# A change to a kernel

A Trainium2 kernel in Tile. Each change is traced through the code before it is run; then its result is given, and at the end why.

## The inputs

From the reference program:

~~~python
kernel_name = 'mk_seq_postln_d1_jaxref_r8_d602ba'
_drawn_inputs = setup_inputs
def setup_inputs(seed: int=0):
    np.random.seed(seed)
    _w = jnp.asarray
    def _L0_attn_setup():
        import jax, jax.numpy as jnp
        import numpy as np
        DIM = 128
        N_HEADS = 16
        B, T = (2, 256)
        key = jax.random.key(seed)
        ks = jax.random.split(key, 9)
        s = 1.0 / np.sqrt(DIM)
        return {'x': jax.random.normal(ks[0], (B, T, DIM), dtype=jnp.float32), 'Wq': jax.random.normal(ks[1], (DIM, DIM), dtype=jnp.float32) * s, 'bq': jnp.zeros((DIM,), dtype=jnp.float32), 'Wk': jax.random.normal(ks[2], (DIM, DIM), dtype=jnp.float32) * s, 'bk': jnp.zeros((DIM,), dtype=jnp.float32), 'Wv': jax.random.normal(ks[3], (DIM, DIM), dtype=jnp.float32) * s, 'bv': jnp.zeros((DIM,), dtype=jnp.float32), 'Wo': jax.random.normal(ks[4], (DIM, DIM), dtype=jnp.float32) * s, 'bo': jnp.zeros((DIM,), dtype=jnp.float32)}
    _L0_attn_in = _L0_attn_setup()
    def _L0_ffn_setup():
        import jax, jax.numpy as jnp
        import numpy as np
        B, S, D, E, F = (2, 128, 128, 14, 256)
        key = jax.random.key(seed)
        k0, k1, k2, k3 = jax.random.split(key, 4)
        h = jax.random.normal(k0, (B, S, D), jnp.float32)
        gate_w = jax.random.normal(k1, (E, D), jnp.float32) * 0.02
        w1 = jax.random.normal(k2, (E, D, F), jnp.float32) * (1.0 / np.sqrt(D).astype(np.float32))
        b1 = jnp.zeros((E, F), jnp.float32)
        w2 = jax.random.normal(k3, (E, F, D), jnp.float32) * (1.0 / np.sqrt(F).astype(np.float32))
        b2 = jnp.zeros((E, D), jnp.float32)
        return {'h': h, 'gate_w': gate_w, 'w1': w1, 'b1': b1, 'w2': w2, 'b2': b2}
    _L0_ffn_in = _L0_ffn_setup()
    _d = {'L0_attn_x': _L0_attn_in['x'], 'L0_attn_Wq': _L0_attn_in['Wq'], 'L0_attn_bq': _L0_attn_in['bq'], 'L0_attn_Wk': _L0_attn_in['Wk'], 'L0_attn_bk': _L0_attn_in['bk'], 'L0_attn_Wv': _L0_attn_in['Wv'], 'L0_attn_bv': _L0_attn_in['bv'], 'L0_attn_Wo': _L0_attn_in['Wo'], 'L0_attn_bo': _L0_attn_in['bo'], 'L0_ffn_gate_w': _L0_ffn_in['gate_w'], 'L0_ffn_w1': _L0_ffn_in['w1'], 'L0_ffn_b1': _L0_ffn_in['b1'], 'L0_ffn_w2': _L0_ffn_in['w2'], 'L0_ffn_b2': _L0_ffn_in['b2']}
    _x0 = _d['L0_attn_x']
    _d['L0_attn_x'] = jax.random.normal(jax.random.fold_in(jax.random.key(seed), 1), (8, 512, 128), dtype=_x0.dtype)
    del _x0
    return _d
def setup_inputs(seed=0):
    import zlib
    import numpy as np
    out = dict(_drawn_inputs(seed))
    spreads = {'L0_attn_bq': (0.0, 0.63),
     'L0_attn_bk': (0.0, 0.8),
     'L0_attn_bv': (0.0, 0.1),
     'L0_attn_bo': (0.0, 0.1),
     'L0_ffn_b1': (0.0, 0.348),
     'L0_ffn_b2': (0.0, 0.1)}
    factors = {}
    for name, (base, spread) in spreads.items():
        noise = np.random.default_rng([zlib.crc32(name.encode()), seed]).standard_normal(out[name].shape)
        drawn = base * np.exp(spread * noise) if base else spread * noise
        out[name] = jnp.asarray(drawn.astype(out[name].dtype))
    for name, factor in factors.items():
        out[name] = (out[name] * factor).astype(out[name].dtype)
    return out
~~~

## The kernel

This version passes the check below. Parts that the changes do not touch are left out, as marked.

~~~python
from contextlib import ExitStack
import concourse.bass as bass
import concourse.tile as tile
from concourse import mybir
from concourse.masks import make_identity
from concourse._compat import with_exitstack
FP = mybir.dt.float32
AF = mybir.ActivationFunctionType
ALU = mybir.AluOpType
AX = mybir.AxisListType
BF = mybir.dt.bfloat16
I32 = mybir.dt.int32
P = 128
HEADS = 16
HD = 8
HS = 32
GH = P // HS
NG = HEADS // GH
PC = 3
KR = PC * PC * HD
KS = KR + PC
RING = 6
LAG = 12
LN_EPS = 1e-5
CLIP = 100.0
NEG = -1.0e30
LOWEST = -3.0e38
BIG = 1.0e6
ROUND = 12582912.0
SB = 2
# ... lines 31 to 49 left out
):
    nc = tc.nc
    B, T, D = x.shape
    E, _, F = w1.shape
    NQ = T // P
    NT = B * NQ
    NFC = F // P
    SCALE = 1.0 / float(D) ** 0.5
    N = B * T
    CAP = N + SB * P
    PW = D + 2
    WW = F + NFC * D + NFC
    BT = SB * P
    EARLY = -(-(2 * (B - 2) * T - E * (BT - 1)) // BT)
    TILES = (2 * N - EARLY * BT + E * (P - 1)) // P
    PAIRS = (TILES - E) // 2
    SINGLES = TILES - 2 * PAIRS
    BLOCKS = [(0, n, SB) for n in range(EARLY)]
# ... lines 68 to 70 left out
    NBLK = len(BLOCKS)
    NU = B * NG
    const = ctx.enter_context(tc.tile_pool(name="const", bufs=1))
    x_v = x.rearrange("b (t p) d -> p (b t) d", p=P)
    out_v = out.rearrange("b (t p) d -> p (b t) d", p=P)
    wnat = const.tile([P, 4, D], FP, tag="wnat", name="wnat")
    for i, w in enumerate((wq, wk, wv, wo)):
        nc.scalar.dma_start(wnat[:, i, :], w)
    x_sb = const.tile([P, NT, D], FP, tag="x_sb", name="x_sb")
    for b in range(B):
        nc.sync.dma_start(x_sb[:, b * NQ : (b + 1) * NQ, :], x_v[:, b * NQ : (b + 1) * NQ, :])
    ident = const.tile([P, P], FP, tag="ident", name="ident")
    make_identity(nc, ident)
    bias_q = const.tile([P, 1], FP, tag="bias_q", name="bias_q")
    bias_k = const.tile([P, 1], FP, tag="bias_k", name="bias_k")
# ... lines 86 to 90 left out
    bv_bc = const.tile([P, D], FP, tag="bv_bc", name="bv_bc")
    bo_bc = const.tile([P, D], FP, tag="bo_bc", name="bo_bc")
    nc.scalar.dma_start(bv_bc, bv.partition_broadcast(P))
    nc.scalar.dma_start(bo_bc, bo.partition_broadcast(P))
    gate_nat = const.tile([E, D], FP, tag="gate_nat", name="gate_nat")
    nc.scalar.dma_start(gate_nat, gate_w)
    b1_nat = const.tile([E * NFC, P], FP, tag="b1_nat", name="b1_nat")
    nc.scalar.dma_start(b1_nat, b1.rearrange("e (c f) -> (e c) f", f=P))
    b2_blk = const.tile([P, NQ, D], FP, tag="b2_blk", name="b2_blk")
# ... lines 100 to 102 left out
    causal_bf = const.tile([P, 2, P], BF, tag="causal_bf", name="causal_bf")
# ... lines 104 to 113 left out
    ident_bf = const.tile([P, P], BF, tag="ident_bf", name="ident_bf")
    make_identity(nc, ident_bf)
    rank = const.tile([P, E], FP, tag="rank", name="rank")
    for e in range(E):
        nc.gpsimd.memset(rank[:, e : e + 1], float(E - e))
    before_bf = const.tile([P, P], BF, tag="before_bf", name="before_bf")
# ... lines 120 to 129 left out
    ones_bf = const.tile([P, P], BF, tag="ones_bf", name="ones_bf")
    nc.gpsimd.memset(ones_bf, 1.0)
    ones = const.tile([P, P], FP, tag="ones", name="ones")
    nc.gpsimd.memset(ones, 1.0)
    power = const.tile([P, NQ], FP, tag="power", name="power")
    nc.gpsimd.memset(power, -0.5)
    def counting(name, shape, pattern, base, mult):
        raw = const.tile([P] + shape, I32, tag=f"{name}_i", name=f"{name}_i")
        nc.gpsimd.iota(raw, pattern=pattern, base=base, channel_multiplier=mult)
        dst = const.tile([P] + shape, FP, tag=name, name=name)
        nc.vector.tensor_copy(dst, raw)
        return dst
    row = counting("row", [1], [[0, 1]], 0, 1)
    base_e = counting("base_e", [E], [[CAP, E]], 0, 0)
    base_w = counting("base_w", [E], [[WW, E]], 0, 0)
    ids = counting("ids", [2, NT], [[N, 2], [P, NT]], 0, 1)
    place = const.tile([P, E], FP, tag="place", name="place")
    nc.vector.tensor_copy(place, base_e)
    wqT = const.tile([P, D], FP, tag="wqT", name="wqT")
    wkT = const.tile([P, D], FP, tag="wkT", name="wkT")
    DE = D + E
    wvX = const.tile([P, DE], FP, tag="wvX", name="wvX")
    woX = const.tile([P, DE], FP, tag="woX", name="woX")
    wvT, woT = wvX[:, 0:D], woX[:, 0:D]
    gate_sum = const.tile([P, E], FP, tag="gate_sum", name="gate_sum")
    gate_bias = const.tile([P, E], FP, tag="gate_bias", name="gate_bias")
    gateT = wvX[:, D:]
    b1T = const.tile([P, E * NFC], FP, tag="b1T", name="b1T")
    v_aug, qr, kr = [], [], []
    for i in range(2):
        va = const.tile([P, NQ, HEADS, HS], FP, tag=f"v_aug{i}", name=f"v_aug{i}")
# ... lines 161 to 163 left out
    minus = const.tile([PC, GH, T], BF, tag="minus", name="minus")
    nc.vector.memset(minus, -1.0)
    ring = const.tile([P, RING, 2, GH, T], BF, tag="ring", name="ring")
    for i in range(RING):
        at = (i - NU % RING) % RING
        qr.append(ring[0:KS, at, 0])
        kr.append(ring[0:KS, at, 1])
        nc.scalar.dma_start(kr[i][KR:KS], minus)
    WR = ring.rearrange("p i s j t -> p (i s j t)").bitcast(FP)
    y_sb = const.tile([P, NT, PW], FP, tag="y_sb", name="y_sb")
    nc.gpsimd.tensor_copy(y_sb[:, :, D + 1], ids[:, 0, :])
    stats = const.tile([P, NT, 2], FP, tag="stats", name="stats")
    w_all = const.tile([P, NT, HS], FP, tag="w_all", name="w_all")
    nc.gpsimd.memset(w_all, 0.0)
    def layernorm_stats(pool, src, t):
        st = pool.tile([P, nc.vector.BN_STATS_DIM], FP, tag="bn", name=f"bn_{t}", bufs=4)
        nc.vector.bn_stats(st, src)
        nc.vector.bn_aggr(stats[:, t, :], st)
    def layernorm_scale(pool, c, n):
        ts = slice(c * NQ, (c + 1) * NQ)
        rstd = pool.tile([P, NQ], FP, tag="rstd", name=f"rstd_{n}_{c}")
        shift = pool.tile([P, NQ], FP, tag="shift", name=f"shift_{n}_{c}")
        nc.gpsimd.tensor_scalar(rstd, stats[:, ts, 1], LN_EPS, 1.0, ALU.add, ALU.mult)
        nc.gpsimd.tensor_tensor(rstd, rstd, power, ALU.pow)
        nc.gpsimd.tensor_tensor(shift, stats[:, ts, 0], rstd, ALU.mult)
        nc.gpsimd.tensor_scalar(shift, shift, -1.0, 0.0, ALU.mult, ALU.add)
        return rstd, shift
    dram = ctx.enter_context(tc.tile_pool(name="dram", bufs=1, space=bass.MemoryType.DRAM))
    XS = dram.tile([E * CAP, PW], FP, tag="XS", name="XS")
    OS = dram.tile([2 * N, D], FP, tag="OS", name="OS")
    scatters = {}
    plan = ctx.enter_context(tc.tile_pool(name="plan", bufs=1))
    into = ctx.enter_context(tc.tile_pool(name="into", bufs=6))
    def scatter(key, dst, idx, src, bound):
        inst = nc.gpsimd.indirect_dma_start(
            dst,
            bass.IndirectOffsetOnAxis(ap=idx, axis=0),
            src,
            None,
            bounds_check=bound,
            oob_is_err=False,
        )
        tc.declare_no_dep(inst.ins, group=key, reason="no two of them write the same row")
        tc.add_to_no_dep_group(key, inst.ins)
        scatters.setdefault(key, []).append(inst.ins)
        return inst
    def after_scatters(inst, those):
        for s in those:
            tc.add_manual_dep(
                inst.ins,
                s.name,
                mybir.DependencyInfo(mybir.DependencyClass.Sync, mybir.DependencyReason.DATA),
                reason="reads what they wrote",
            )
    UN = 5
    BSTEP = NG * UN
    with tc.tile_pool(name="work", bufs=2) as work, tc.tile_pool(
        name="scratch", bufs=2, space=bass.MemoryType.DRAM
    ) as scratch, tc.tile_pool(
        name="ps_m", bufs=2, space=bass.MemoryType.PSUM
    ) as ps_m, ExitStack() as inner, tc.manual_schedule():
        probs = inner.enter_context(tc.tile_pool(name="probs", bufs=6))
        ps_u = inner.enter_context(
            tc.tile_pool(name="ps_u", bufs=3, space=bass.MemoryType.PSUM)
        )
        def bank(name, dt=FP):
            return ps_m.tile([P, 2048 // mybir.dt.size(dt)], dt, tag="bank", name=name)
        def unit(name):
            return ps_u.tile([P, 2, T], FP, tag="unit", name=name)
        wt = bank("wt")
        for i in range(4):
            nc.tensor.transpose(wt[:, i * P : (i + 1) * P], wnat[:, i, :], ident)
        for i, dst in enumerate((wqT, wkT)):
            nc.vector.tensor_copy(
                dst.rearrange("p (g d j) -> p g d j", j=GH, d=HD),
                wt[:, i * P : (i + 1) * P].rearrange("p (g j d) -> p g d j", j=GH, d=HD),
            )
        for i, dst in ((2, wvT), (3, woT)):
            nc.vector.tensor_copy(dst, wt[:, i * P : (i + 1) * P])
        gt = bank("gt")
        nc.tensor.transpose(gt[:, 0:E], gate_nat, ident[:E, :E])
        nc.vector.tensor_copy(gateT, gt[:, 0:E])
        bo_t = bank("bo_t")
        nc.tensor.transpose(bo_t[:, 0:P], bv_bc, ident)
        bvT = work.tile([P, T], FP, tag="num", name="bvT")[:, 0:P]
        nc.vector.tensor_copy(bvT, bo_t[:, 0:P])
        nc.tensor.matmul(bo_t[:, P : 2 * P], bvT, woT, start=True, stop=True)
        nc.vector.tensor_tensor(bo_bc, bo_bc, bo_t[:, P : 2 * P], ALU.add)
        nc.tensor.transpose(bo_t[:, 2 * P : 3 * P], bo_bc, ident)
        boT = work.tile([P, T], FP, tag="num", name="boT")[:, 0:P]
        nc.vector.tensor_copy(boT, bo_t[:, 2 * P : 3 * P])
        gp = bank("gp")
        for i, w in enumerate((wnat[:, 3, :], boT, ones)):
            nc.tensor.matmul(gp[:, i * P : i * P + E], w, gateT, start=True, stop=True)
        for i, dst in enumerate((woX[:, D:], gate_bias, gate_sum)):
            nc.vector.tensor_copy(dst, gp[:, i * P : i * P + E])
        bt = bank("bt")
        nc.tensor.transpose(bt[:, 0 : E * NFC], b1_nat, ident[: E * NFC, : E * NFC])
        nc.vector.tensor_copy(b1T, bt[:, 0 : E * NFC])
        jobs = {}
        def at(step, fn, *args):
            jobs.setdefault(step, []).append((fn, args))
        xTs, attns, pieces = {}, {}, {}
        def load_xT(b):
            tp = bank(f"xt_{b}")
            for t in range(NQ):
                nc.tensor.transpose(tp[:, t * P : (t + 1) * P], x_sb[:, b * NQ + t, :], ident)
            xTs[b] = work.tile([P, T], FP, tag="xT", name=f"xT_{b}")
            nc.scalar.copy(xTs[b], tp)
        xgs, lgs = {}, {}
        def wide_bank(name):
            ps = bank(name)
            return ps[:, 0 : 2 * DE].rearrange("p (t w) -> p t w", w=DE)
        def values(b):
            xgs[b] = work.tile([P, NQ, E], FP, tag="xg", name=f"xg_{b}", bufs=4)
            for half in range(2):
                vp = wide_bank(f"v_{b}_{half}")
                ts = slice(2 * half, 2 * half + 2)
                for t in range(2):
                    nc.tensor.matmul(
                        vp[:, t, :],
                        xTs[b][:, (2 * half + t) * P : (2 * half + t + 1) * P],
                        wvX,
                        start=True,
                        stop=True,
                    )
                nc.scalar.copy(
# ... lines 291 to 297 left out
        def split(step, b, w, bias, nm):
            ps = bank(f"{nm}_{b}")
            nc.tensor.matmul(ps, w, xTs[b], start=True, stop=True)
            pc = work.tile([P, PC, T], BF, tag=f"{nm}pc", name=f"{nm}pc_{b}", bufs=1)
            nc.scalar.activation(pc[:, 0, :], ps, AF.Identity, bias=bias)
            rest = work.tile([P, T], FP, tag=f"{nm}rest", name=f"{nm}rest_{b}", bufs=1)
# ... lines 304 to 306 left out
            sc = scratch.tile([NG * HD, PC, GH, T], BF, tag=f"{nm}sc", name=f"{nm}sc_{b}")
            pieces[nm, b] = sc
            def store(cs):
                for c in cs:
                    nc.sync.dma_start(sc[:, c].rearrange("d j t -> d j t"), pc[:, c, :])
            def others():
                nc.scalar.copy(pc[:, 1, :], rest)
                nc.vector.tensor_tensor(pc[:, 2, :], rest, pc[:, 1, :], ALU.subtract)
            if step < 0:
                others()
                store(range(PC))
            else:
                at(step + 1, others)
                at(step + 1, store, (0,))
                at(step + 2, store, (1, 2))
        def load_rows(u):
            b, g = divmod(u, NG)
            q, k = (
                pieces[nm, b][g * HD : (g + 1) * HD].rearrange("d c j t -> d c (j t)")
# ... lines 326 to 339 left out
        def scores(ps, col, u, j, qb, first):
            W = (qb + 1) * P
            nc.tensor.matmul(
                ps[:, col : col + W],
                qr[u % RING][0:KR, j, qb * P : (qb + 1) * P],
                kr[u % RING][0:KR, j, :W],
                start=first,
                stop=False,
                skip_group_check=True,
            )
        def mask(out, n):
            nc.tensor.matmul(
                out,
                ident_bf,
                causal_bf[:, 0:n, :],
                start=False,
                stop=True,
                skip_group_check=True,
            )
        def front(u, i):
            if i == 0:
                marks[u] = work.tile([P, GH, 8], FP, tag="mx", name=f"mx_{u}")
            mx = marks[u]
            ps = unit(f"f_{u}_{i}")
            for half in range(2):
                bk = ps[:, half, :]
                if i == 0:
                    for s in range(2):
                        scores(bk, s * 2 * P, u, 2 * half + s, 1, s == 0)
                    mask(bk.rearrange("p (s k) -> p s k", s=2)[:, :, P:], 2)
                elif i < 3:
                    j = 2 * (i - 1) + half
                    scores(bk, 0, u, j, 2, True)
                    scores(bk, 3 * P, u, j, 0, False)
                    mask(bk[:, 2 * P :].rearrange("p (s k) -> p s k", s=2), 2)
                else:
                    scores(bk, 0, u, 2 * (i - 3) + half, 3, True)
                    mask(bk[:, 3 * P :].unsqueeze(1), 1)
            if i == 0:
                nc.vector.reduce_max(
                    mx[:, :, 5], ps.rearrange("p b (s k) -> p (b s) k", s=2), axis=AX.X
                )
            elif i < 3:
                j = 2 * (i - 1)
                nc.vector.reduce_max(
                    mx[:, j : j + 2, 1:5],
                    ps.rearrange("p b (s k) -> p b s k", k=P),
                    axis=AX.X,
                )
            else:
                j = 2 * (i - 3)
                nc.vector.reduce_max(mx[:, j : j + 2, 7], ps, axis=AX.X)
            if i == 2:
                nc.vector.reduce_max(mx[:, :, 6], mx[:, :, 1:4], axis=AX.X)
        def shift_pieces(u):
            mx = marks.pop(u)[:, :, 4:8]
            mp = work.tile([P, PC, GH, NQ], BF, tag="mp", name=f"mp_{u}")
            rest = work.tile([P, GH, NQ], FP, tag="mrest", name=f"mrest_{u}")
            nc.gpsimd.tensor_copy(mp[:, 0], mx)
            nc.gpsimd.tensor_tensor(rest, mx, mp[:, 0], ALU.subtract)
            nc.gpsimd.tensor_copy(mp[:, 1], rest)
            nc.gpsimd.tensor_tensor(mp[:, 2], rest, mp[:, 1], ALU.subtract)
            marks[u] = mp
        def shift_rows(u):
            mp = marks.pop(u)
            n = PC * NQ * GH
            tp = bank(f"mt_{u}", BF)
            nc.tensor.transpose(tp[:n, :P], mp.rearrange("p c j q -> p (c j q)"), ident_bf)
            mt = work.tile([n, P], BF, tag="mt", name=f"mt_{u}")
            nc.scalar.copy(mt, tp[:n, :P])
            nc.sync.dma_start(
                qr[u % RING][KR:KS].rearrange("c j (q t) -> c (j q) t", t=P),
                mt,
            )
        avs, pts, outs, sums = {}, {}, {}, {}
        QUICK = B - 2
        PLAN = (12, 13, 14, 15, 16, 16, 20)
        def shifted(ps, col, u, j, kb, first):
            W = T - kb * P
            nc.tensor.matmul(
                ps[:, col : col + W],
                kr[u % RING][:, j, kb * P : (kb + 1) * P],
                qr[u % RING][:, j, kb * P :],
                start=first,
                stop=True,
                skip_group_check=True,
            )
        def select(pt, view, n):
            nc.gpsimd.affine_select(
                out=view,
                in_=view,
                pattern=[[0, k] for k in n] + [[1, P]],
                compare_op=ALU.is_ge,
                fill=0.0,
                base=0,
                channel_multiplier=-1,
            )
        def back(u, i):
            ps = unit(f"b_{u}_{i}")
            for half in range(2):
                bk = ps[:, half, :]
                if i < 2:
                    shifted(bk, 0, u, 2 * i + half, 0, True)
                elif i < 4:
                    j = 2 * (i - 2) + half
                    shifted(bk, 0, u, j, 1, True)
                    shifted(bk, 3 * P, u, j, 3, False)
                else:
                    for s in range(2):
                        shifted(bk, s * 2 * P, u, 2 * half + s, 2, s == 0)
            pt = probs.tile([P, 2, T], FP, tag="pt", name=f"pt_{u}_{i}")
            nc.scalar.activation(pt, ps, AF.Exp, scale=SCALE)
            if i < 2:
                select(pt, pt[:, :, 0:P], (2,))
            elif i < 4:
                for c in (0, 3):
                    select(pt, pt[:, :, c * P : (c + 1) * P], (2,))
            else:
                select(pt, pt.rearrange("p b (s k) -> p (b s) k", s=2)[:, :, 0:P], (4,))
            pts[u, i] = pt
        def product(u, kb):
            b, g = divmod(u, NG)
            if kb == 0:
                avs[u] = bank(f"av_{u}")
            W = T - kb * P
            for j in range(GH):
                if kb == 2:
                    p = pts[u, 4][:, j // 2, j % 2 * 2 * P :][:, :W]
                else:
                    first = 0 if kb == 0 else 2
                    p = pts[u, first + j // 2][:, j % 2, (3 * P if kb == 3 else 0) :][:, :W]
                nc.tensor.matmul(
                    avs[u][HS * j : HS * (j + 1), kb * P :],
                    v_aug[b % 2][:, kb, g * GH + j, :],
# ... lines 474 to 477 left out
        def evacuate(u):
            outs[u] = work.tile([P, T], FP, tag="oT", name=f"oT_{u}", bufs=3)
            nc.scalar.copy(outs[u], avs.pop(u))
            b, g = divmod(u, NG)
            if b < QUICK:
                if g == 0:
                    sums[b] = scratch.tile([NG, P, T], FP, tag="osc", name=f"osc_{b}")
                nc.sync.dma_start(sums[b][g], outs.pop(u))
        RW = HEADS * T // P
        def divisors(b):
            sc = sums[b].rearrange("g (j s) t -> (g j) s t", s=HS)
            den = work.tile([P, RW], FP, tag="den", name=f"den_{b}")
            for i in range(P // RW):
                rows = slice(i * HEADS // 2, (i + 1) * HEADS // 2)
                nc.sync.dma_start(
                    den[i * RW : (i + 1) * RW, :],
                    sc[rows, HD, :].rearrange("h (c t) -> h c t", t=RW),
                )
            num = work.tile([P, T], FP, tag="num", name=f"num_{b}")
            nc.sync.dma_start(num, sc[:, 0:HD, :])
            outs["n", b] = num, den
        def invert(b):
            num, den = outs["n", b]
            nc.vector.reciprocal(den, den)
            rd = scratch.tile([HEADS, T], FP, tag="rd", name=f"rd_{b}")
            nc.sync.dma_start(rd.rearrange("h (c t) -> (h c) t", t=RW), den)
            rec = work.tile([P, T], FP, tag="recT", name=f"recT_{b}", bufs=1)
            nc.sync.dma_start(rec, rd.unsqueeze(1).to_broadcast([HEADS, HD, T]))
            outs["n", b] = num, rec
        def multiply(b):
            num, rec = outs.pop(("n", b))
            eng = nc.gpsimd if b < B - 3 else nc.vector
            eng.tensor_tensor(num, num, rec, ALU.mult)
            outs["a", b] = num, outs.pop(("x", b))
        def divide(u):
            b, g = divmod(u, NG)
            oT = outs.pop(u)
            tr = bank(f"tr_{u}")
            for qb in range(NQ):
                nc.tensor.transpose(
                    tr[:, qb * P : (qb + 1) * P], oT[:, qb * P : (qb + 1) * P], ident
                )
            tr_v = tr.rearrange("p (q j s) -> p q j s", j=GH, s=HS)
            rec = work.tile([P, NQ, GH, 1], FP, tag="rec", name=f"rec_{u}")
            nc.vector.reciprocal(rec, tr_v[:, :, :, HD : HD + 1])
            if g == 0:
                attns[b] = work.tile(
                    [P, NQ, NG, GH, HD], FP, tag="attn", name=f"attn_{b}", bufs=1
                )
            nc.vector.tensor_tensor(
                attns[b][:, :, g],
                tr_v[:, :, :, 0:HD],
                rec.to_broadcast([P, NQ, GH, HD]),
                ALU.mult,
            )
        def project(b):
            attn = attns.pop(b)
            tp = bank(f"at_{b}")
            for qb in range(NQ):
                nc.tensor.transpose(
                    tp[:, qb * P : (qb + 1) * P],
                    attn[:, qb].rearrange("p g j d -> p (g j d)"),
                    ident,
                )
            aT = work.tile([P, T], FP, tag="aT", name=f"aT_{b}", bufs=1)
            nc.scalar.copy(aT, tp)
            outs["a", b] = aT, outs.pop(("x", b))
        def add_bias(b):
            xb = work.tile([P, NQ, D], FP, tag="xb", name=f"xb_{b}")
            nc.gpsimd.tensor_tensor(
                xb,
                x_sb[:, b * NQ : (b + 1) * NQ, :],
                bo_bc.unsqueeze(1).to_broadcast([P, NQ, D]),
                ALU.add,
            )
            outs["x", b] = xb
        def residual(b):
            aT, xb = outs.pop(("a", b))
            lgs[b] = work.tile([P, NQ, E], FP, tag="lg", name=f"lg_{b}")
            xg = xgs.pop(b)
            for half in range(2):
                op = wide_bank(f"op_{b}_{half}")
                ts = slice(2 * half, 2 * half + 2)
                for t in range(2):
                    nc.tensor.matmul(
                        op[:, t, :],
                        aT[:, (2 * half + t) * P : (2 * half + t + 1) * P],
                        woX,
                        start=True,
                        stop=True,
                    )
                nc.vector.tensor_tensor(
                    y_sb[:, b * NQ + 2 * half : b * NQ + 2 * half + 2, 0:D],
                    op[:, :, 0:D],
                    xb[:, ts, :],
                    ALU.add,
                )
                nc.vector.tensor_tensor(lgs[b][:, ts, :], op[:, :, D:], xg[:, ts, :], ALU.add)
        def statistics(b, blocks):
            for qb in blocks:
                layernorm_stats(work, y_sb[:, b * NQ + qb, 0:D], b * NQ + qb)
        def load_weights(e):
            at_e = WR[:, e * WW : (e + 1) * WW]
            nc.sync.dma_start(at_e[:, 0:F], w1[e])
            nc.sync.dma_start(
                at_e[:, F : F + NFC * D].rearrange("p (c d) -> p c d", c=NFC),
                w2[e].rearrange("(c p) d -> p c d", p=P),
            )
            nc.vector.tensor_copy(at_e[:, F + NFC * D :], b1T[:, e * NFC : (e + 1) * NFC])
        def route(b):
            ts = slice(b * NQ, (b + 1) * NQ)
            def rt(name, shape, dt=FP):
                return work.tile([P] + shape, dt, tag=name, name=f"{name}_{b}")
            def over_e(a):
                return a.to_broadcast([P, NQ, E])
# ... lines 593 to 604 left out
            def normalise(blocks):
                for i in blocks:
                    t = b * NQ + i
                    nc.scalar.activation(
                        y_sb[:, t, 0:D],
                        y_sb[:, t, 0:D],
                        AF.Identity,
                        bias=shift[:, i : i + 1],
                        scale=rstd[:, i : i + 1],
                    )
# ... lines 615 to 631 left out
            second = work.tile([P, NQ, PW], FP, tag="second", name=f"second_{b}")
# ... lines 633 to 691 left out
        def fill_place():
            place_i = plan.tile([P, E], I32, tag="place_i", name="place_i")
            nc.vector.tensor_copy(place_i, place)
            return place_i
        def fill(place_i, e):
            eng = (nc.sync, nc.scalar)[e % 2]
            to = eng.value_load(
                place_i[0:1, e : e + 1], min_val=e * CAP, max_val=e * CAP + N
            )
            inst = eng.dma_start(
                XS[bass.ds(to, BT), :].rearrange("(p s) w -> p s w", s=SB),
                y_sb[:, 0:SB, :],
            )
            tc.declare_no_dep(inst.ins, group="XS", reason="no two of them write the same row")
            tc.add_to_no_dep_group("XS", inst.ins)
            scatters.setdefault("XS", []).append(inst.ins)
        def planning(n, base, count, blocks, tiles, limit=None):
            size = float(tiles * P)
            def pl(name, shape=(E,), dt=FP, bufs=1):
                return plan.tile([P, *shape], dt, tag=name, name=f"{name}_{n}", bufs=bufs)
# ... lines 712 to 766 left out
            if count is not None:
                valid = pl("valid", (P,))
                nc.vector.tensor_copy(valid, bp[:, 2 * P : 3 * P])
                yield
                beyond = pl(f"beyond_{tiles}", (tiles, P))
                for s in range(tiles):
                    nc.vector.tensor_scalar(
                        beyond[:, s, :], valid, float(s * P), row, ALU.subtract, ALU.is_le
# ... lines 775 to 778 left out
        bases = [
            plan.tile([P, E], FP, tag=f"base_{n}", name=f"base_{n}") for n in range(2)
        ]
        def in_blocks(name, count, size, shift):
            n = plan.tile([P, E], FP, tag=name, name=name)
            nc.vector.tensor_scalar(
                n, count, 1.0 / size, shift + 0.25 / size, ALU.mult, ALU.add
            )
            nc.vector.tensor_scalar(n, n, ROUND, -ROUND, ALU.add, ALU.add)
            return n
        def tokens(n, base):
            count = plan.tile([P, E], FP, tag=f"count_{n}", name=f"count_{n}")
            nc.vector.tensor_tensor(count, place, base, ALU.subtract)
            return count
        def plan_early():
            full = in_blocks("full", tokens(0, base_e), BT, -0.5)
            yield from planning(0, base_e, None, full, SB, EARLY)
        def plan_late():
            for n, tiles, limit in ((1, SB, PAIRS), (2, 1, None)):
                count = tokens(n, bases[n - 1])
                left = in_blocks(f"left_{n}", count, P, (P - 1.0) / P - 0.5)
                if n == 1:
                    left = in_blocks("pairs", left, SB, -0.5)
                yield from planning(n, bases[n - 1], count, left, tiles, limit)
                yield
        def step_of(u, i):
            return u * UN + i
        def proceed(step, steps, pace):
            for _ in range(pace):
                if next(steps, steps) is steps:
                    return
            at(step + 1, proceed, step + 1, steps, pace)
        for e in range(E):
            place_of = ((e + 1) * WW - 1) // (GH * T)
            at(step_of(NU - RING + place_of, UN) + LAG + 3, load_weights, e)
        for b in range(B):
            s0 = (b - 1) * BSTEP
# ... lines 816 to 820 left out
            for g in range(NG):
                u = b * NG + g
                at(max(step_of(u - RING, UN) + LAG, s0 + (10, 13, 15, 18)[g], -1), load_rows, u)
        for u in range(NU):
            b, g = divmod(u, NG)
            f, k = step_of(u, 0), step_of(u, 0) + LAG
            at(f + 4, shift_pieces, u)
            at(f + 7, shift_rows, u)
# ... lines 829 to 832 left out
            at(k + 6, evacuate, u)
            if b >= QUICK and u < NU - 1:
                at(k + 7, divide, u)
            if g < NG - 1:
                continue
            if b < QUICK:
# ... lines 839 to 841 left out
                at(k + 15, multiply, b)
                r = k + (17 if b == QUICK - 1 else 22)
            elif b < B - 1:
                at(k + 3, add_bias, b)
                at(k + 8, project, b)
                r = k + 9
            else:
                at(k, add_bias, b)
                break
            at(r, residual, b)
            if b == QUICK - 1:
                at(r, statistics, b, range(NQ))
                at(r + 2, proceed, r + 2, route(b), 1)
            elif b < QUICK:
                at(r + 1, statistics, b, (0, 1))
                at(r + 2, statistics, b, (2, 3))
                at(r + 3, proceed, r + 3, route(b), 1)
            else:
                at(r + 1, statistics, b, range(NQ))
                at(r + 2, proceed, r + 2, route(b), 2)
            if b == B - 3:
                early = plan_early()
                for n in PLAN:
                    at(r + n, next, early, None)
                r_early = r + PLAN[-1] + 1
        blocks = {}
        def load(i):
            of, n, tiles = BLOCKS[i]
            at_row = nc.sync.value_load(
                wheres[of][0:1, 0, n : n + 1], min_val=0, max_val=E * CAP - tiles * P
            )
            xb = into.tile([P, SB, PW], FP, tag="xb", name=f"bxb_{i}")[:, 0:tiles, :]
            inst = nc.sync.dma_start(
                xb, XS[bass.ds(at_row, tiles * P), :].rearrange("(s p) w -> p s w", p=P)
            )
            if i == 0:
                early_rows = scatters["XS"][: 2 * NQ * (B - 2)]
                assert len(early_rows) == 2 * NQ * (B - 2)
                after_scatters(inst, early_rows)
            if i < EARLY:
                tc.declare_no_dep(
                    inst.ins,
                    group="XS",
                    keep=early_rows if i == 0 else (),
                    reason="rows of the first sequences, and behind the first load",
                )
                tc.add_to_no_dep_group("XS", inst.ins)
            elif i == EARLY:
                after_scatters(inst, scatters["XS"])
            blocks[i] = [xb]
        AHEAD = 4
        for i in range(AHEAD):
            at(r_early, load, i)
        s = -2
        while s < NU * UN + LAG + 1 or s + 1 in jobs:
            s += 1
            if 0 <= s - LAG < NU * UN:
                back(*divmod(s - LAG, UN))
            if 0 <= s < NU * UN:
                front(*divmod(s, UN))
            for fn, args in jobs.pop(s, ()):
                fn(*args)
        inner.close()
        ffn = inner.enter_context(tc.tile_pool(name="ffn", bufs=3, reuse_waits="tile"))
        ps_x, ps_h, ps_o = (
            inner.enter_context(
                tc.tile_pool(
                    name=n, bufs=2, space=bass.MemoryType.PSUM, reuse_waits="tile"
                )
            )
            for n in ("ps_x", "ps_h", "ps_o")
        )
        def weights(i):
            of, n, _ = BLOCKS[i]
            at_w = nc.scalar.value_load(
                wheres[of][0:1, 1, n : n + 1], min_val=0, max_val=(E - 1) * WW
            )
            wt = ffn.tile([P, WW], FP, tag="wt", name=f"wt_{i}", bufs=4)
            nc.scalar.copy(wt, WR[:, bass.ds(at_w, WW)])
            blocks[i].insert(1, wt)
        def turn(i):
            of, n, tiles = BLOCKS[i]
            xb = blocks[i][0]
            tp = ps_x.tile([P, BT], FP, tag="x", name=f"x_{i}")[:, 0 : tiles * P]
            for s in range(tiles):
                nc.tensor.transpose(tp[:, s * P : (s + 1) * P], xb[:, s, 0:D], ident)
            xT = ffn.tile([P, BT], FP, tag="xT", name=f"bxT_{i}")[:, 0 : tiles * P]
            nc.vector.tensor_copy(xT, tp)
            to = xb[:, :, D + 1]
            if of:
                to = ffn.tile([P, SB], FP, tag="to", name=f"bto_{i}")[:, 0:tiles]
                nc.vector.tensor_tensor(to, xb[:, :, D + 1], beyonds[of][:, :, n], ALU.max)
            to_i = ffn.tile([P, SB], I32, tag="to_i", name=f"bto_i_{i}", bufs=NBLK)[:, 0:tiles]
            nc.vector.tensor_copy(to_i, to)
            blocks[i] += [xT, to_i]
        def expert_in(i):
            xb, wt, xT, to_i = blocks[i]
            hp = ps_h.tile([P, NFC, BT], FP, tag="h", name=f"h_{i}")[:, :, 0 : xT.shape[1]]
            hT = ffn.tile([P, NFC, BT], FP, tag="hT", name=f"hT_{i}")[:, :, 0 : xT.shape[1]]
            for f in range(NFC):
                nc.tensor.matmul(
                    hp[:, f, :], wt[:, f * P : (f + 1) * P], xT, start=True, stop=True
                )
            for f in range(NFC):
                c = F + NFC * D + f
                nc.scalar.activation(
                    hT[:, f, :], hp[:, f, :], AF.Gelu, bias=wt[:, c : c + 1]
                )
            blocks[i].append(hT)
        def expert_out(i):
            xb, wt, xT, to_i, hT = blocks.pop(i)
            op = ps_o.tile([P, SB, D], FP, tag="o", name=f"o_{i}")
            ob = ffn.tile([P, SB, D], FP, tag="ob", name=f"ob_{i}", bufs=8)
            tiles = BLOCKS[i][2]
            for s in range(tiles):
                for f in range(NFC):
                    nc.tensor.matmul(
                        op[:, s, :],
                        hT[:, f, s * P : (s + 1) * P],
                        wt[:, F + f * D : F + (f + 1) * D],
                        start=(f == 0),
                        stop=(f == NFC - 1),
                    )
            for s in range(tiles):
                nc.vector.tensor_scalar(
                    ob[:, s, :], op[:, s, :], xb[:, s, D : D + 1], 0.0, ALU.mult, ALU.add
                )
                scatter("OS", OS[:, :], to_i[:, s : s + 1], ob[:, s, :], 2 * N - 1)
        acc = z_sb = x_sb
        def biases(c):
            ts = slice(c * NQ, (c + 1) * NQ)
            wp = bank(f"wp_{c}")
            nc.tensor.transpose(
                wp[:, 0:P],
                w_all[:, ts, :].rearrange("p t s -> p (t s)"),
                ident,
            )
            wT = ffn.tile([P, P], FP, tag="wT", name=f"wT_{c}")
            nc.vector.tensor_copy(wT, wp[:, 0:P])
            bp = bank(f"bp_{c}")
            nc.tensor.matmul(
                bp, wT, b2_blk.rearrange("p t d -> p (t d)"), start=True, stop=True
            )
            nc.vector.tensor_tensor(
                acc[:, ts, :],
                bp.rearrange("p (t d) -> p t d", d=D),
                y_sb[:, ts, 0:D],
                ALU.add,
            )
        def begin(i):
            weights(i)
            turn(i)
        u, b = NU - 1, B - 1
        last_route = route(b)
        def go_on(n):
            for _ in range(n):
                next(last_route, None)
        def fills(es):
            for e in es:
                fill(place_i, e)
        begin(0)
        divide(u)
        begin(1)
        project(b)
        expert_in(0)
        residual(b)
        statistics(b, range(NQ))
        for i in range(NBLK):
            if i + AHEAD < NBLK:
                load(i + AHEAD)
            if i < 3:
                go_on(1)
            if i == 3:
                place_i = fill_place()
                late = plan_late()
                fills(range(0, 4))
                go_on(4)
            if i == 4:
                fills(range(4, 8))
                go_on(4)
            if i + 2 < NBLK:
                begin(i + 2)
            if i < 3:
                go_on(1)
            for _ in range(2 if i == 3 else i in (4, 5, 7, 8, 9, 10)):
                next(late)
            if i + 1 < NBLK:
                expert_in(i + 1)
            if i < 3:
                go_on(1)
            if i == 5:
                fills(range(8, E))
            if 3 <= i < 11:
                next(late, None)
            expert_out(i)
            if i >= 12 and i % 4 == 0 and (i - 12) // 4 < B:
                biases((i - 12) // 4)
        for steps in (last_route, late):
            assert next(steps, steps) is steps
        out_k = OS.rearrange("(k t p) d -> k p t d", k=2, p=P)
        got, sums, scales = {}, {}, {}
        def gather(c):
            got[c] = []
            for k, eng in enumerate((nc.sync, nc.scalar)):
                o = ffn.tile([P, NQ, D], FP, tag=f"o{k}", name=f"o{k}_{c}", bufs=6)
                inst = eng.dma_start(o, out_k[k][:, c * NQ : (c + 1) * NQ, :])
                if c == 0:
                    after_scatters(inst, scatters["OS"])
                got[c].append(o)
        def add_up(c):
            sums[c] = bank(f"sum_{c}").rearrange("p (t d) -> p t d", d=D)
            parts = acc[:, c * NQ : (c + 1) * NQ, :], *got.pop(c)
            for i, part in enumerate(parts):
                nc.tensor.matmul(sums[c], ident, part, start=(i == 0), stop=(i == 2))
        def residual_2(c):
            ts = slice(c * NQ, (c + 1) * NQ)
            z = z_sb[:, ts, :]
            nc.vector.tensor_scalar(z, sums.pop(c), CLIP, -CLIP, ALU.min, ALU.max)
            nc.vector.tensor_tensor(z, z, y_sb[:, ts, 0:D], ALU.add)
            for i in range(NQ):
                layernorm_stats(ffn, z_sb[:, c * NQ + i, :], c * NQ + i)
            scales[c] = layernorm_scale(ffn, c, 1)
        def store(c):
            rstd, shift = scales.pop(c)
            for i in range(NQ):
                t = c * NQ + i
# ... lines 1068 to 1075 left out
            nc.sync.dma_start(out_v[:, ts, :], z_sb[:, ts, :])
        inner.close()
        ffn = inner.enter_context(tc.tile_pool(name="tail", bufs=3, reuse_waits="tile"))
        for c in range(6):
# ... lines 1080 to 1088 left out
_INS = [
# ... lines 1090 to 1104 left out
_OUTS = [((8, 512, 128), "float32")]
def kernel(**inputs):
# ... lines 1107 to 1110 left out
    from concourse.bass_utils import run_bass_kernel_spmd as _run
    nc = _bacc.Bacc("TRN2", target_bir_lowering=False, num_devices=1)
    arrays, args = {}, []
    for name in _INS:
        a = _np.ascontiguousarray(inputs[name])
        arrays[f"in_{name}_dram"] = a
        args.append(nc.dram_tensor(f"in_{name}_dram", a.shape, _mybir.dt.from_np(a.dtype), kind="ExternalInput").ap())
    for i, (shape, dtype) in enumerate(_OUTS):
        dt = _mybir.dt.from_np(_np.dtype(dtype))
        args.append(nc.dram_tensor(f"out_{i}_dram", shape, dt, kind="ExternalOutput").ap())
    with _tile.TileContext(nc) as tc:
        kernel_body(tc, *args)
    r = _run(nc, [arrays], core_ids=[0])
    got = tuple(r.results[0][f"out_{i}_dram"] for i in range(len(_OUTS)))
    return got[0]
~~~

## The check

Each version is built for the chip and then run in the instruction-level simulator with its race detector on. The run must end, and the outputs must be finite and agree with the reference within bounds. A version can fail by a data race, a semaphore race, a deadlock, NaN or inf, wrong values, a read of memory that it has not written, or a refusal by the build. The simulator fills memory that was never written with NaN and refuses most reads of bytes that still belong to an earlier tile. Tile gives a tile its slot at its first write; tiles of one tag take their slots in the order in which the code first writes them, while other ready work may be reordered; a deadlock over slots is found when the kernel is built. The race detector takes semaphore waits and drains, with what follows from them, as order. Queue order serves between TensorE's matmuls and transposes, except in the row-tile case below; on another engine it does not order a compute instruction's write after an earlier compute instruction's read, whatever the distance. It also counts as data races, when nothing orders them, two engines on one PSUM bank and 32-partition quadrant, reads included; two matmuls from different row tiles of one tiling mode into one bank and quadrant; and two Pool instructions in which different Q7 cores both read or both write the same 16 partitions, the cores being counted from each operand's start partition. A wait on an engine's compute instruction covers its earlier compute instructions. Most reads of SBUF or PSUM bytes last written under another tensor's name are refused, padding included.

## Change 1, to the kernel above

~~~diff
--- before.py
+++ after.py
@@ -222,8 +222,11 @@
     ) as scratch, tc.tile_pool(
         name="ps_m", bufs=2, space=bass.MemoryType.PSUM
     ) as ps_m, ExitStack() as inner, tc.manual_schedule():
-        probs = inner.enter_context(tc.tile_pool(name="probs", bufs=6))
-        ps_u = inner.enter_context(
+        FIRST = 2
+        first = inner.enter_context(tc.tile_pool(name="first", bufs=1))
+        held = inner.enter_context(ExitStack())
+        probs = held.enter_context(tc.tile_pool(name="probs", bufs=6))
+        ps_u = held.enter_context(
             tc.tile_pool(name="ps_u", bufs=3, space=bass.MemoryType.PSUM)
         )
         def bank(name, dt=FP):
@@ -413,7 +416,8 @@
             )
         avs, pts, outs, sums = {}, {}, {}, {}
         QUICK = B - 2
-        PLAN = (12, 13, 14, 15, 16, 16, 20)
+        TURNED = 2
+        PLAN = (16, 17, 18, 18, 19, 20, 21)
         def shifted(ps, col, u, j, kb, first):
             W = T - kb * P
             nc.tensor.matmul(
@@ -435,21 +439,39 @@
                 channel_multiplier=-1,
             )
         def back(u, i):
+            on_pe = u >= NU - TURNED
+            def hide(out):
+                if on_pe:
+                    nc.tensor.matmul(
+                        out,
+                        causal_bf[:, 0, :],
+                        ident_bf,
+                        start=False,
+                        stop=True,
+                        skip_group_check=True,
+                    )
             ps = unit(f"b_{u}_{i}")
             for half in range(2):
                 bk = ps[:, half, :]
                 if i < 2:
                     shifted(bk, 0, u, 2 * i + half, 0, True)
+                    hide(bk[:, 0:P])
                 elif i < 4:
                     j = 2 * (i - 2) + half
                     shifted(bk, 0, u, j, 1, True)
                     shifted(bk, 3 * P, u, j, 3, False)
+                    hide(bk[:, 0:P])
+                    hide(bk[:, 3 * P :])
                 else:
                     for s in range(2):
                         shifted(bk, s * 2 * P, u, 2 * half + s, 2, s == 0)
+                    for s in range(2):
+                        hide(bk[:, s * 2 * P : (s * 2 + 1) * P])
             pt = probs.tile([P, 2, T], FP, tag="pt", name=f"pt_{u}_{i}")
             nc.scalar.activation(pt, ps, AF.Exp, scale=SCALE)
-            if i < 2:
+            if on_pe:
+                pass
+            elif i < 2:
                 select(pt, pt[:, :, 0:P], (2,))
             elif i < 4:
                 for c in (0, 3):
@@ -858,7 +880,7 @@
                 at(r + 3, proceed, r + 3, route(b), 1)
             else:
                 at(r + 1, statistics, b, range(NQ))
-                at(r + 2, proceed, r + 2, route(b), 2)
+                at(r + 4, proceed, r + 4, route(b), 2)
             if b == B - 3:
                 early = plan_early()
                 for n in PLAN:
@@ -889,49 +911,32 @@
             elif i == EARLY:
                 after_scatters(inst, scatters["XS"])
             blocks[i] = [xb]
-        AHEAD = 4
-        for i in range(AHEAD):
-            at(r_early, load, i)
-        s = -2
-        while s < NU * UN + LAG + 1 or s + 1 in jobs:
-            s += 1
-            if 0 <= s - LAG < NU * UN:
-                back(*divmod(s - LAG, UN))
-            if 0 <= s < NU * UN:
-                front(*divmod(s, UN))
-            for fn, args in jobs.pop(s, ()):
-                fn(*args)
-        inner.close()
-        ffn = inner.enter_context(tc.tile_pool(name="ffn", bufs=3, reuse_waits="tile"))
-        ps_x, ps_h, ps_o = (
-            inner.enter_context(
-                tc.tile_pool(
-                    name=n, bufs=2, space=bass.MemoryType.PSUM, reuse_waits="tile"
-                )
-            )
-            for n in ("ps_x", "ps_h", "ps_o")
-        )
         def weights(i):
             of, n, _ = BLOCKS[i]
             at_w = nc.scalar.value_load(
                 wheres[of][0:1, 1, n : n + 1], min_val=0, max_val=(E - 1) * WW
             )
-            wt = ffn.tile([P, WW], FP, tag="wt", name=f"wt_{i}", bufs=4)
+            pool = first if i % (2 * FIRST) < FIRST else ffn
+            wt = pool.tile([P, WW], FP, tag="wt", name=f"wt_{i}", bufs=FIRST)
             nc.scalar.copy(wt, WR[:, bass.ds(at_w, WW)])
             blocks[i].insert(1, wt)
         def turn(i):
             of, n, tiles = BLOCKS[i]
             xb = blocks[i][0]
-            tp = ps_x.tile([P, BT], FP, tag="x", name=f"x_{i}")[:, 0 : tiles * P]
+            if i < FIRST:
+                tp = bank(f"x_{i}")[:, 0 : tiles * P]
+            else:
+                tp = ps_x.tile([P, BT], FP, tag="x", name=f"x_{i}")[:, 0 : tiles * P]
             for s in range(tiles):
                 nc.tensor.transpose(tp[:, s * P : (s + 1) * P], xb[:, s, 0:D], ident)
-            xT = ffn.tile([P, BT], FP, tag="xT", name=f"bxT_{i}")[:, 0 : tiles * P]
+            pool, n = (first, FIRST) if i < FIRST else (ffn, 3)
+            xT = pool.tile([P, BT], FP, tag="xT", name=f"bxT_{i}", bufs=n)[:, 0 : tiles * P]
             nc.vector.tensor_copy(xT, tp)
             to = xb[:, :, D + 1]
             if of:
                 to = ffn.tile([P, SB], FP, tag="to", name=f"bto_{i}")[:, 0:tiles]
                 nc.vector.tensor_tensor(to, xb[:, :, D + 1], beyonds[of][:, :, n], ALU.max)
-            to_i = ffn.tile([P, SB], I32, tag="to_i", name=f"bto_i_{i}", bufs=NBLK)[:, 0:tiles]
+            to_i = first.tile([P, SB], I32, tag="to_i", name=f"bto_i_{i}", bufs=NBLK)[:, 0:tiles]
             nc.vector.tensor_copy(to_i, to)
             blocks[i] += [xT, to_i]
         def expert_in(i):
@@ -967,6 +972,34 @@
                     ob[:, s, :], op[:, s, :], xb[:, s, D : D + 1], 0.0, ALU.mult, ALU.add
                 )
                 scatter("OS", OS[:, :], to_i[:, s : s + 1], ob[:, s, :], 2 * N - 1)
+        def begin(i):
+            weights(i)
+            turn(i)
+        AHEAD = 4
+        START = 3
+        for i in range(AHEAD):
+            at(r_early, load, i)
+        for i in range(FIRST):
+            at(r_early + START + i, begin, i)
+        s = -2
+        while s < NU * UN + LAG + 1 or s + 1 in jobs:
+            s += 1
+            if 0 <= s - LAG < NU * UN:
+                back(*divmod(s - LAG, UN))
+            if 0 <= s < NU * UN:
+                front(*divmod(s, UN))
+            for fn, args in jobs.pop(s, ()):
+                fn(*args)
+        held.close()
+        ffn = held.enter_context(tc.tile_pool(name="ffn", bufs=3, reuse_waits="tile"))
+        ps_x, ps_h, ps_o = (
+            held.enter_context(
+                tc.tile_pool(
+                    name=n, bufs=2, space=bass.MemoryType.PSUM, reuse_waits="tile"
+                )
+            )
+            for n in ("ps_x", "ps_h", "ps_o")
+        )
         acc = z_sb = x_sb
         def biases(c):
             ts = slice(c * NQ, (c + 1) * NQ)
@@ -988,9 +1021,6 @@
                 y_sb[:, ts, 0:D],
                 ALU.add,
             )
-        def begin(i):
-            weights(i)
-            turn(i)
         u, b = NU - 1, B - 1
         last_route = route(b)
         def go_on(n):
@@ -999,11 +1029,9 @@
         def fills(es):
             for e in es:
                 fill(place_i, e)
-        begin(0)
+        expert_in(0)
         divide(u)
-        begin(1)
         project(b)
-        expert_in(0)
         residual(b)
         statistics(b, range(NQ))
         for i in range(NBLK):
~~~

### Trace

1. The hunks, in order.
- H1: new SBUF pool `first` (bufs=1) on `inner`; `probs` and `ps_u` move to a nested stack `held`; `FIRST = 2`.
- H2: `TURNED = 2`; `PLAN` becomes (16, 17, 18, 18, 19, 20, 21).
- H3: for `u >= NU - TURNED`, `back` adds `hide` matmuls into the `unit` banks and drops the Pool `select` on `pt`.
- H4: `route(b)` of the last branch starts at `r + 4`.
- H5: the main loop moves down; `wt` alternates between `first` and `ffn`, bufs=2; `tp` comes from `bank` for i < 2; in `turn`, `pool, n = (first, FIRST) if i < FIRST else (ffn, 3)`; `to_i` moves to `first`.
- H6: `begin(0)`, `begin(1)` become jobs at `r_early + 3 + i`; `held.close()` precedes `ffn`, `ps_x`, `ps_h`, `ps_o`.
- H7, H8: the old `begin` goes; `expert_in(0)` moves before `divide(u)`.

2. Constants. B=8, T=512, NQ=4, NU=32, NFC=2, WW=514, BT=256, N=4096. EARLY = ceil((6144 − 3570)/256) = 11. TILES = (8192 − 2816 + 1778)//128 = 55, PAIRS = 20, SINGLES = 15. Lines 68 to 70, which extend `BLOCKS`, are left out. `plan_late` runs `planning` for n = 1 (tiles 2) and n = 2 (tiles 1), and `load` uses `wheres[of][0:1, 0, n : n + 1]`, so later blocks carry `of` 1 or 2 and a column n.

3. H3: is `hide` the right mask? The banks in `back` hold keys on partitions and queries on columns; `select` keeps column − partition ≥ 0. In `front`, `mask` computes `ident_bf.T @ causal_bf`, adding causal[q, k] with queries on partitions. `hide` computes `causal_bf[:, 0, :].T @ ident_bf`, so out[k, q] gains causal[q, k]. That is the same mask transposed, as the layout needs. Both operands are bf16 SBUF tiles [128, 128] and the output is 128 fp32 PSUM columns. The fill of `causal_bf` (lines 104 to 113) is left out.

4. Does `hide` add, or overwrite? The Trainium skill, PSUM — Partial Sum Buffer, states that a first matmul clears the bits of its bank and a later one adds where a bit is set. For i<2, `shifted(..., 0, True)` writes columns 0:512. For i = 2, 3, kb=1 writes 0:384 with start, and kb=3 writes 384:512. For i=4, the writes are 0:256 and 256:512, and the hides hit 0:128 and 256:384. Every hidden column has its bit set, so the mask adds. Exp of SCALE·(−1e30) gives 0, the value `select` filled. All these matmuls are 128-column outputs on TensorE in queue order. `shifted` uses KS = 75 rows, and `front` already follows 72-row `scores` with a 128-row `mask`; both start at partition 0, so the row tile does not change.

5. H2, H4: timing. For b=5, u=23, k = 115+12 = 127, r = 144. `route(5)` starts at 146, pace 1. `early` now advances at 160 to 165, with `r_early` = 166 (165 before). For b=6, u=27, k=147, r=156, so `route(6)` moves from 158 to 160, pace 2. At step 160 the first `next(early)` was registered in the b=5 trip, before the b=6 `proceed`, so it runs first. It reads `place` in `tokens(0, base_e)` ahead of any update by `route(6)`. Before the change the read was at 156 against 158. The order is kept. When `bases` is written depends on left-out lines of `planning`.

6. H6: are the weights in `WR` before `begin(0)` at step 169? `load_weights(e)` runs at (26 + place_of + 1)·5 + 15. For e=0, place_of=0, step 150. For e=13, place_of = 7195//2048 = 3, step 165. All 14 precede 169 and 170. The last ring reads in `back` are at u=31, steps 167 to 171, in slot (31 − 2)... `qr[i]` sits at `(i - 2) % 6`; u=31 gives i=1, slot 5, and u=30 gives slot 4. The weights fill slots 0 to 3. The dynamic read of `WR`, bounded by (E − 1)·WW plus WW, stays in those slots, so it does not meet the ring reads of `back`. `load(0..3)` at 166 creates `blocks[i]` before `begin`.

7. Slots. `first` "wt" (2 slots) takes i = 0, 1, 4, 5; `ffn` "wt" takes 2, 3, 6, 7. `begin(4)` runs in trip i=2, after `expert_out(0)` in trip 0. `begin(5)` runs in trip 3, after `expert_out(1)`. `begin(6)` runs in trip 4, after `expert_out(2)`. Each slot is released by earlier code. `bank("x_0")` at 169 and `x_1` at 170 are written and copied out within one job. `av_30` lives from 167 to `evacuate` at 168, `tr_30` is at 169, and `av_31` lasts until 173. One slot of `ps_m` remains for short banks, used one after another. PSUM is 2+6 banks, then 2+2+2+2, so 8 each time.

8. SBUF. `first` adds 2·2056 + 2·1024 + a small `to_i` set, about 7.6 KiB, during attention. The left-out tiles prevent a total, so a refusal for space stays open. `inner.close()` at the tail closes `held` and then `first`, in stack order.

9. H5: the name `n` in `turn`. It is set by `of, n, tiles = BLOCKS[i]`, then overwritten by `pool, n = (first, FIRST) if i < FIRST else (ffn, 3)`. It is read afterwards in `beyonds[of][:, :, n]` under `if of:`. Blocks 0 to 10 have of=0 and skip the read. From i=11 on, n is always 3. Block (1,0) reads column 3, not column 0. Block (1,19) reads column 3, not 19. Every single (2, n) reads column 3 of `beyonds[2]`.

10. What does the column decide? `beyond[:, s, :]` is `valid − s·P <= row`, of shape [P, tiles, P], with one column per block. Column 3 is in bounds and written. `to = max(id, beyond)` pushes rows past a block's valid count out of range, and `scatter` drops them (`oob_is_err=False`, bound 2N−1). The scaling (lines 775 to 778) is left out. With column 3 for all blocks, each block uses the valid count of block 3 of its plan.

11. Follow it. Singles are the remainders of experts, with counts that differ: some are full at 128, most are partial. Unused blocks have other counts again. Take a block whose count exceeds that of column 3. Its real rows from valid₃ upward are dropped, and those `OS` rows are never written. Such a block exists unless column 3 holds the largest count of both plans. A block with fewer valid rows lets filler through. `fill` copies `y_sb[:, 0:SB, :]`, whose ids are 0 to 255, so those `OS` rows get wrong finite values or repeated writes. These scatters are in the no-dependency group "OS".

12. The unwritten rows. `gather` reads all of `out_k` by DMA into `o0`, `o1`. Never-written DRAM holds NaN. If the run got past that read, `add_up` multiplies by `ident`, and 0·NaN would spread NaN over a whole column of `sums[c]`. `residual_2` then applies min with 100 and max with −100. The Trainium skill does not say whether these pass NaN on. If they do not, the output on that path would be finite and wrong.

13. Weighing. The shadowed `n` is a fault on every schedule, from block 11 onward. Filler rows let through can make two unordered scatters write one `OS` row, which would be met before the gather; whether that happens depends on the data. Dropped rows give NaN at `gather`. A space refusal is possible but unproven. The forecast is failure, most likely NaN from unwritten `OS` rows, with a race, wrong values or an unwritten read behind it.

Verdict before the run: it produces NaN or inf (chance of passing: 4 in 100).

### Result

The version failed with a data race.

~~~text
RaceCondition: Single-core race (core 0)
WRITE(OS_183) without proper synchronization with prior op WRITE(OS_183) that updates DMASW2_49 to 176, but this WRITE only waited on DMASW2_49 >= 160. Both are SDMA packets (numbered per (queue, engine) ring, over the whole run, in the order their producers registered them): prior is packet #82 on SWDGE queue 0 (qPoolDynamic) engine 3; current is packet #87 on SWDGE queue 0 (qPoolDynamic) engine 13: different SDMA engines of one queue, and nothing but a waited semaphore orders packets across engines. Remedy: wait the earlier DMA's semaphore before issuing the later one, or keep every packet o [cut]
Prior Instruction I-6089 :  PL DMACopy wait:S[DVE_49]>=672 out=[dt.float32@OS_183_set:[[128, 8192], [1, 128]]] in=[dt.float32@ob_9_6081_set:[[256, 128], [1, 128]], dt.int32@bto_i_9_5935_set:[[2, 128], [1, 1]], R[Pool_val_8191_6087]] queue=qPoolDynamic mode=Copy oob_is_err=False cce_op=AluOpType.bypass single_packet=False ant_dge_precooked=False  update:S[DMASW2_49]+=16
Current Instruction I-6204 :  PL DMACopy wait:S[DVE_49]>=687 out=[dt.float32@OS_183_set:[[128, 8192], [1, 128]]] in=[dt.float32@ob_11_6192_set+128:[[256, 128], [1, 128]], dt.int32@bto_i_11_6068_set+1:[[2, 128], [1, 1]], R[Pool_val_8191_6202]] queue=qPoolDynamic mode=Copy oob_is_err=False cce_op=AluOpType.bypass single_packet=False ant_dge_precooked=False  update:S[DMASW7_49]+=16
~~~

## Trying a fix

Step 9 found it: the tile count overwrites `n` in `turn`. `ob_11`, offset by 128, with `bto_i_11` column 1, is the second tile of block 11, the first block to read `beyonds`; its unmasked rows meet those of `ob_9`, tile 0. The block's column must survive.

~~~diff
--- before.py
+++ after.py
@@ -930,6 +930,6 @@
             for s in range(tiles):
                 nc.tensor.transpose(tp[:, s * P : (s + 1) * P], xb[:, s, 0:D], ident)
-            pool, n = (first, FIRST) if i < FIRST else (ffn, 3)
-            xT = pool.tile([P, BT], FP, tag="xT", name=f"bxT_{i}", bufs=n)[:, 0 : tiles * P]
+            pool, slots = (first, FIRST) if i < FIRST else (ffn, 3)
+            xT = pool.tile([P, BT], FP, tag="xT", name=f"bxT_{i}", bufs=slots)[:, 0 : tiles * P]
             nc.vector.tensor_copy(xT, tp)
             to = xb[:, :, D + 1]
~~~

With `slots` for the count, `beyonds[of][:, :, n]` reads the block's own column again, so filler rows go out of bounds and no two scatters share an `OS` row. Shapes, slots and space stay as in the version that was built and ran up to block 11. What remains open is a fault after that point, in the later blocks or the tail, and the values behind the transposed mask; both look sound. Chance of passing: 92 in 100.

The patched version passed the check.

The passing run confirms that the overwritten `n` was the fault and that no later one fails this check; the patched version was not run on a chip. The patch cures the fault: each block reads its own column of `beyonds`, with no wait added. It gives up nothing of the change, since `slots` carries the same counts, 2 and 3. What overwrote `n` is the slot count, 2 or 3, and not the number of tiles, which stays in `tiles`. That each block's own column puts exactly its filler rows out of bounds rests on left-out lines of `planning`; the passing run agrees with it.

## Why change 1 failed

The deciding rule is in the message, and the Trainium skill, DMA: Bandwidth & Descriptors, agrees: only a waited semaphore orders packets across SDMA engines. `declare_no_dep` with "no two of them write the same row" takes that order away. Before the change each block's own column kept the rows distinct, so the declaration was true. A chip would be harmed (not run): a surplus row can land over a real result.

The trace in hindsight. Steps 9 to 11 found the cause; step 13 ranked its effects wrongly. It set the race aside with "whether that happens depends on the data" and chose NaN. Dropped rows depend on the data in the same way: a count above column 3's drops rows, and a count below it admits filler.

Step 11 tested the first case ("unless column 3 holds the largest count") and named the second without the mirror test: rows past a block's count pass unless column 3 holds the smallest count of its plan. It also did not note that every filler id 0 to 255 has a real writer too, so an admitted row means a second write unless that writer's row was itself dropped.

The printed order decides the rank; step 13 saw it ("met before the gather") and still put NaN first. `expert_out(11)` scatters inside the loop, while `gather` runs after it, behind `after_scatters(inst, scatters["OS"])`. The failing run stopped at the race, so the NaN path was not reached; the patched version passed.

Step 4's "All these matmuls are 128-column outputs", read as PSUM columns, holds for `hide` and for `shifted` with `kb` = 3; the other calls of `shifted` write 256 to 512.

To carry over. When an edit binds a name that the function already uses, check every later read of that name. Where it feeds the indices of scatters declared free of dependencies, test for repeated rows first, since those writes come before any read of the result.
